# A change to a kernel

A Trainium2 kernel in raw Bass. Each change is traced through the code before it is run; then its result is given, and at the end why.

## The inputs

From the reference program:

~~~python
kernel_name = 'mk_macaron_d4_jaxref_r8_46a4c3'
~~~

The reference program's inputs, by name, type and shape:

~~~text
L0_attn_x: float32 [2, 1024, 128]
L0_attn_log_A: float32 [128]
L0_attn_B_w: float32 [128, 128]
L0_attn_B_b: float32 [128]
L0_attn_C_w: float32 [128, 128]
L0_attn_C_b: float32 [128]
L0_ffn_cn_w1: float32 [128, 128]
L0_ffn_cn_b1: float32 [128]
L0_ffn_cn_w2: float32 [128, 64]
L0_ffn_cn_b2: float32 [64]
L0_ffn_cn_w3: float32 [64, 32]
L0_ffn_cn_b3: float32 [32]
L0_ffn_cn_w4: float32 [32, 1]
L0_ffn_cn_b4: float32 [1]
L0_ffn_gc_w1: float32 [128, 64]
L0_ffn_gc_b1: float32 [64]
L0_ffn_gc_w2: float32 [64, 32]
L0_ffn_gc_b2: float32 [32]
L0_ffn_gc_w3: float32 [32, 1]
L0_ffn_gc_b3: float32 [1]
L0_ffn_adaptive_range: float32 [1]
L1_attn_Wq: float32 [128, 128]
L1_attn_bq: float32 [128]
L1_attn_Wk: float32 [128, 128]
L1_attn_bk: float32 [128]
L1_attn_Wv: float32 [128, 128]
L1_attn_bv: float32 [128]
L1_attn_Wo: float32 [128, 128]
L1_attn_bo: float32 [128]
L1_ffn_router_w: float32 [128, 8]
L1_ffn_up_w: float32 [7, 128, 512]
L1_ffn_gate_w: float32 [7, 128, 512]
L1_ffn_down_w: float32 [7, 512, 128]
L1_ffn_shared_up_w: float32 [128, 512]
L1_ffn_shared_gate_w: float32 [128, 512]
L1_ffn_shared_down_w: float32 [512, 128]
L2_attn_norm_w: float32 [128]
L2_attn_norm_b: float32 [128]
L2_attn_qkv_w: float32 [384, 128]
L2_attn_qkv_b: float32 [384]
L2_attn_proj_w: float32 [128, 128]
L2_attn_proj_b: float32 [128]
L2_ffn_w1_w: float32 [512, 128]
L2_ffn_w1_s: float32 [512]
L2_ffn_w2_w: float32 [512, 128]
L2_ffn_w2_s: float32 [512]
L2_ffn_h1_w: float32 [512, 512]
L2_ffn_h1_s: float32 [512]
L2_ffn_h2_w: float32 [512, 512]
L2_ffn_h2_s: float32 [512]
L2_ffn_w3_w: float32 [128, 512]
L2_ffn_w3_s: float32 [128]
L3_attn_norm1_w: float32 [128]
L3_attn_norm2_w: float32 [128]
L3_attn_g_wq: float32 [128, 128]
L3_attn_g_kv_down: float32 [128, 32]
L3_attn_g_k_up: float32 [32, 32]
L3_attn_g_v_up: float32 [32, 32]
L3_attn_g_wo: float32 [128, 128]
L3_attn_l_wq: float32 [128, 128]
L3_attn_l_wk: float32 [128, 32]
L3_attn_l_wv: float32 [128, 32]
L3_attn_l_wo: float32 [128, 128]
L3_ffn_Wg: float32 [128, 32]
L3_ffn_W1: float32 [32, 128, 64]
L3_ffn_W2: float32 [32, 64, 128]
L3_ffn_W3: float32 [32, 128, 64]
L3_ffn_Ws1: float32 [128, 128]
L3_ffn_Ws2: float32 [128, 128]
L3_ffn_Ws3: float32 [128, 128]
~~~

## The kernel

This version passes the check below. Parts that the changes do not touch are left out, as marked.

~~~python
from contextlib import ExitStack
import numpy as np
import concourse.bass as bass
from concourse import mybir
ALU = mybir.AluOpType
ACT = mybir.ActivationFunctionType
AX = mybir.AxisListType
F32 = mybir.dt.float32
BF16 = mybir.dt.bfloat16
U16 = mybir.dt.uint16
I32 = mybir.dt.int32
P = 128
D = 128
NB, T = 2, 1024
N = NB * T
NT = N // P
CH = 512
NC = N // CH
TPC = CH // P
LN_EPS = 1e-5
def columns(widths):
    at, out = 0, {}
# ... lines 23 to 26 left out
ROW = D + 1
# ... lines 28 to 42 left out
class Steps:
    def __init__(self, eng, sem):
        self.eng, self.sem, self.n = eng, sem, 0
# ... lines 46 to 53 left out
class Core:
    def __init__(self, nc, ctx):
        self.nc, self.ctx = nc, ctx
        self.stage_sems = []
        self.x = self.sb(ctx, "x", [P, NT, D])
        self.xn_row = self.sb(ctx, "xn_row", [P, NT, ROW])
        self.xn = self.xn_row[:, :, 0:D]
        self.xnT = self.sb(ctx, "xnT", [P, N])
        self.stats = self.sb(ctx, "stats", [P, NT, 6])
        self.meanvar = self.sb(ctx, "meanvar", [P, NT, 2])
        self.rstd = self.sb(ctx, "rstd", [P, NT])
        self.zero = self.sb(ctx, "zero", [P, 8 * ROW])
        self.spare = self.sb(ctx, "spare", [P, NT + 8])
        self.mhalf = self.sb(ctx, "mhalf", [P, NT])
        self.const = self.sb(ctx, "const", [P, CONST_W])
        self.psum = ctx.enter_context(nc.psum_tensor("psum", [P, 8, CH], F32))
    def sb(self, ctx, name, shape, dt=F32):
        return ctx.enter_context(self.nc.sbuf_tensor(name, shape, dt))
# ... lines 72 to 75 left out
    def sem(self, ctx, name):
        s = self.nc.alloc_semaphore(name, num=self.first_stage_sem + len(self.stage_sems))
        self.stage_sems.append(s)
        return s
    def block(self, ctx):
        sems, self.stage_sems = self.stage_sems, []
        def close():
            self.nc.all_engine_barrier(sems_to_clear=range(sems[0].num, sems[-1].num + 1))
            for s in sems:
# ... lines 85 to 90 left out
class LayerNorm:
    BANKS = (6, 7)
    def __init__(self, core, ctx, tag, x_in=None, banks=BANKS, ahead=0):
        self.k = core
        self.banks = banks
        self.ahead = ahead
        self.x_in = x_in
        self.var_ready = core.sem(ctx, tag + "var_ready")
        self.eps_added = core.sem(ctx, tag + "eps_added")
        self.rstd_ready = core.sem(ctx, tag + "rstd_ready")
        self.stat_step = core.sem(ctx, tag + "stat_step")
        self.xn_ready = core.sem(ctx, tag + "xn_ready")
        self.turned = core.sem(ctx, tag + "turned")
        self.xnT_ready = core.sem(ctx, tag + "xnT_ready")
# ... lines 105 to 114 left out
    def normalise(self, v, c):
        k = self.k
        v.wait_ge(self.var_ready, TPC * (c + 1 - self.ahead))
        v.wait_ge(self.rstd_ready, c + 1 - self.ahead)
# ... lines 119 to 127 left out
    def pool(self, g):
        k = self.k
        for c in range(self.ahead, NC):
# ... lines 131 to 134 left out
            g.tensor_tensor(k.rstd[:, a:b], k.rstd[:, a:b], k.mhalf[:, a:b], ALU.pow).then_inc(self.rstd_ready, 1)
# ... lines 136 to 148 left out
class Ahead:
    def __init__(self, core, ctx, tag, src, dst, behind=None):
        self.k, self.src, self.dst, self.behind = core, src, dst, behind
        self.stat_step = core.sem(ctx, tag + "stat_step")
        self.var_ready = core.sem(ctx, tag + "var_ready")
        self.eps_added = core.sem(ctx, tag + "eps_added")
        self.rstd_ready = core.sem(ctx, tag + "rstd_ready")
        self.xn_ready = core.sem(ctx, tag + "xn_ready")
# ... lines 157 to 166 left out
    def normalise(self, v, c):
        k = self.k
        v.wait_ge(self.var_ready, TPC * (c + 1))
        v.wait_ge(self.rstd_ready, c + 1)
        for t in range(TPC * c, TPC * (c + 1)):
            v.tensor_scalar(self.dst[:, t, :], self.src[:, t, :], k.meanvar[:, t, 0:1], k.rstd[:, t:t + 1],
                            ALU.subtract, ALU.mult).then_inc(self.xn_ready, 1)
    def pool(self, g, c):
# ... lines 175 to 179 left out
        g.tensor_tensor(k.rstd[:, a:b], k.rstd[:, a:b], k.mhalf[:, a:b], ALU.pow).then_inc(self.rstd_ready, 1)
def first_loads(core, sp, dram, loads):
    def chunk(c):
        rows = dram["x"][c * CH:(c + 1) * CH, :].rearrange("(t p) d -> p t d", p=P)
        sp.dma_start(core.x[:, TPC * c:TPC * (c + 1), :], rows).then_inc(core.x_in[c], 16)
# ... lines 185 to 187 left out
    tile, name, sem = loads[0]
# ... lines 189 to 191 left out
def later_loads(core, sp, dram, loads, sorted_x, routed_y, cleared):
    for tile, name, sem in loads[1:]:
        sp.dma_start(tile, dram[name]).then_inc(sem, 16)
    sp.wait_ge(core.zero_set, 1)
    for call in range(2):
        for rows in (sorted_x[call], routed_y[call][0:sorted_x[call].shape[0], :]):
            K, W = rows.shape[0] // (8 * P), 8 * rows.shape[1]
            zeros = core.zero[:, 0:W].unsqueeze(1).broadcast_to([P, K, W])
            sp.dma_start(rows.rearrange("(k p r) w -> p k (r w)", p=P, r=8), zeros).then_inc(cleared, 16)
def coupling_stage(core, w0, w0_in, tag, loading=None):
    nc = core.nc
    CYCLES, LAYERS = 3, 4
    SUMS = 1.0 / T
    HALF = P // 2
    def w(name, rows=P):
        a, n = L0_COLS[name]
        return w0[0:rows, a:a + n]
    with ExitStack() as ctx:
        ln = LayerNorm(core, ctx, tag, core.x_in if loading else None)
# ... lines 211 to 262 left out
        def _(v):
# ... lines 264 to 270 left out
                s.chain(v.tensor_reduce(behind[:, :], core.c("earlier"), AX.X, ALU.add))
# ... lines 272 to 279 left out
            for b in range(NB):
                v.wait_ge(ln.xnT_ready, NC // NB * (b + 1))
                v.tensor_reduce(ctx_sum[:, b:b + 1], core.xnT[:, b * T:(b + 1) * T], AX.X, ALU.add).then_inc(sum_ready, 1)
# ... lines 283 to 305 left out
        def _(pe):
# ... lines 307 to 310 left out
            for cyc in range(CYCLES):
# ... lines 312 to 314 left out
                for layer, name, rows, cols, ctx_name, ctx_rows, ctx_cols, ctx_in in (
# ... lines 316 to 324 left out
                    for c in range(NC):
                        pe.wait_ge(hid_ready, cyc * (3 * NC) + (layer - 1) * NC + c + 1)
                        pe.matmul(core.psum[0:cols, 4 * ((layer + 1) % 2) + c, :], w(name, rows), hid[layer - 1][:, c, :],
# ... lines 328 to 335 left out
        def _(act):
# ... lines 337 to 349 left out
            for cyc in range(CYCLES):
                for layer, rows, bias in ((0, 128, "cn_b1"), (1, 64, "cn_b2"), (2, 128, "cn_b3")):
                    for c in range(NC):
                        act.wait_ge(pe_out, cyc * (LAYERS * NC) + layer * NC + c + 1)
                        act.activation(hid[layer][:, c, :], core.psum[0:rows, 4 * ((layer + 1) % 2) + c, :], ACT.Gelu,
                                       bias=w(bias, rows)).then_inc(hid_ready, 1)
# ... lines 356 to 360 left out
def scan_stage(core, w0, tag):
    nc = core.nc
    CPB = T // CH
    def w(name, rows=P):
        a, n = L0_COLS[name]
        return w0[0:rows, a:a + n]
    with ExitStack() as ctx:
        ln = LayerNorm(core, ctx, tag)
# ... lines 369 to 425 left out
def top1_stage(core, ahead, w1, w1_in, dram_experts, sorted_x, routed_y, cleared, scattered, returned, call, tag):
# ... lines 427 to 430 left out
    BLOCKS = (N + (E - 1) * (P - 1)) // P
    SHARED, EARLY = NC * HT, 6
    LATE = SHARED - EARLY
    GROUPS = [range(0, 2)] + [range(k, k + 4) for k in range(2, BLOCKS, 4)]
    group_of = {k: i for i, ks in enumerate(GROUPS) for k in ks}
# ... lines 436 to 438 left out
    with ExitStack() as ctx:
        ln = LayerNorm(core, ctx, tag, ahead=ahead)
# ... lines 441 to 458 left out
        rows = core.sb(ctx, tag + "rows", [P, BLOCKS, ROW])
# ... lines 460 to 464 left out
        upper = core.sb(ctx, tag + "upper", [P, 2, CH])
# ... lines 466 to 501 left out
        def _(sp):
# ... lines 503 to 507 left out
            for i, ks in enumerate(GROUPS):
                sp.dma_start(rows[:, ks[0]:ks[-1] + 1, :], blocks_x[:, ks[0]:ks[-1] + 1, :]).then_inc(rows_in[i], 16)
# ... lines 510 to 514 left out
        def _(g):
            ln.pool(g)
            for n in range(EARLY):
                g.wait_ge(silu_ready, n + 1)
                g.wait_ge(upper_ready, n + 1)
                g.tensor_tensor(hid[:, n // HT, n % HT, :], silu[:, n % 2, :], upper[:, n % 2, :], ALU.mult).then_inc(early_ready, 1)
# ... lines 521 to 532 left out
        def _(act):
            def gate(n):
# ... lines 535 to 538 left out
                if n < EARLY:
                    act.wait_ge(up_pe, n + 1)
                    act.activation(upper[:, n % 2, :], core.psum[:, UP[n % 2], :], ACT.Copy).then_inc(upper_ready, 1)
# ... lines 542 to 564 left out
        def _(pe):
# ... lines 566 to 602 left out
            def turn(k):
# ... lines 604 to 606 left out
                pe.transpose(core.psum[:, TURN, 0:P], rows[:, k, 0:D], core.c("ident")).then_inc(turn_pe, 1)
# ... lines 608 to 670 left out
        def _(v):
# ... lines 672 to 711 left out
            def multiply(n, dst):
                v.wait_ge(silu_ready, n + 1)
                v.wait_ge(up_pe, n + 1)
                v.tensor_tensor(dst, silu[:, n % 2, :], core.psum[:, UP[n % 2], :], ALU.mult).then_inc(hid_ready, 1)
# ... lines 716 to 719 left out
            def numbers(i):
                ks = GROUPS[i]
                v.wait_ge(rows_in[i], 16)
                number, spare = rows[:, ks[0]:ks[-1] + 1, D], core.spare[:, ks[0]:ks[-1] + 1]
                s.chain(v.scalar_tensor_tensor(unused[:, 0:len(ks)], number, 0.0, spare, ALU.is_equal, ALU.mult))
                v.tensor_tensor(token[:, ks[0]:ks[-1] + 1], number, unused[:, 0:len(ks)], ALU.add).then_inc(token_ready, 1)
# ... lines 726 to 757 left out
def mlp_stage(core, w2, w2_in, tag, ahead, norms):
# ... lines 759 to 763 left out
    with ExitStack() as ctx:
        ln = LayerNorm(core, ctx, tag, ahead=ahead)
# ... lines 766 to 790 left out
        def _(act):
# ... lines 792 to 801 left out
            with act.Fori(0, NC) as c:
                for layer, dst, scale in ((0, h1, "sh1"), (1, h2, "sh2")):
                    for j in range(HT):
                        n = layer * HT + j
                        act.wait_ge(hid_pe, c * GELUS + n + 1)
                        act.activation(dst[:, j, :], core.psum[:, HID[n % 2], :], ACT.Gelu, scale=w(scale, j)).then_inc(gelu_ready, 1)
# ... lines 808 to 868 left out
class Norm:
    BANKS = (6, 7)
    def __init__(self, core, ctx, tag, src, dst, rms=False, eps=LN_EPS, ahead=0):
        self.ahead = ahead
        self.k, self.src, self.dst, self.rms, self.eps = core, src, dst, rms, eps
        self.square = core.sb(ctx, tag + "square", [P, NT])
        self.stat_step = core.sem(ctx, tag + "stat_step")
        self.var_ready = core.sem(ctx, tag + "var_ready")
        self.pool_step = core.sem(ctx, tag + "pool_step")
        self.rstd_ready = core.sem(ctx, tag + "rstd_ready")
        self.xn_ready = core.sem(ctx, tag + "xn_ready")
        self.turned = core.sem(ctx, tag + "turned")
        self.xnT_ready = core.sem(ctx, tag + "xnT_ready")
# ... lines 882 to 889 left out
    def normalise(self, v, c):
        k = self.k
        v.wait_ge(self.var_ready, TPC * (c + 1 - self.ahead))
        v.wait_ge(self.rstd_ready, c + 1 - self.ahead)
        for t in range(TPC * c, TPC * (c + 1)):
            if self.rms:
                ins = v.tensor_scalar(self.dst[:, t, :], self.src[:, t, :], k.rstd[:, t:t + 1], None, ALU.mult)
            else:
                ins = v.tensor_scalar(self.dst[:, t, :], self.src[:, t, :], k.meanvar[:, t, 0:1], k.rstd[:, t:t + 1],
# ... lines 899 to 906 left out
    def pool(self, g):
        k = self.k
        s = Steps(g, self.pool_step)
        for c in range(self.ahead, NC):
# ... lines 911 to 918 left out
            g.tensor_tensor(r, r, k.mhalf[:, a:b], ALU.pow).then_inc(self.rstd_ready, 1)
    def tensor(self, pe, c):
# ... lines 921 to 923 left out
        for t in range(TPC):
            if c >= self.ahead:
                pe.wait_ge(self.xn_ready, TPC * (c - self.ahead) + t + 1)
            ins = pe.transpose(k.psum[:, self.BANKS[c % 2], t * P:(t + 1) * P], self.dst[:, TPC * c + t, :], k.c("ident"))
        ins.then_inc(self.turned, 1)
    def scalar(self, act, c, gain=1.0, bias=0.0):
        k = self.k
        act.wait_ge(self.turned, c + 1)
        act.activation(k.xnT[:, c * CH:(c + 1) * CH], k.psum[:, self.BANKS[c % 2], :], ACT.Identity, bias=bias, scale=gain).then_inc(self.xnT_ready, 1)
def norm_stage(core, tag):
    with ExitStack() as ctx:
        ln = Norm(core, ctx, tag, core.x, core.xn)
        block = core.block(ctx)
        @block.gpsimd
        def _(g):
            ln.pool(g)
        @block.vector
        def _(v):
            ln.vector(v)
# ... lines 943 to 958 stand in the diff
                sp.wait_ge(self.spilled[i][odd], 16 * chunks // 2)
    def load(self, sp, n):
        slot = n % self.ring
        sem = self.stack_in[slot]
        for half in range(HALVES):
            load_queries(sp, self.scratch, n, lambda i: self.qs[part_rows(i), slot, half, :, :].rearrange("r h t -> r (h t)"), half, sem)
        k = self.scratch[1].rearrange("p b (g d h) t -> d p (b g) (h t)", d=HD, h=GROUP)
        if self.scratch[1].shape[2] == P:
            load_keys(sp, k[:, :, n, :], lambda i: self.ks[part_rows(i), slot, :, :].rearrange("r h t -> r (h t)"), sem)
        else:
            head = n % GPB
            load_keys(sp, k[:, :, n // GPB, head * T:(head + 1) * T], lambda i: self.ks[part_rows(i), slot, :], sem)
class Split:
    PARTS = 3
    def __init__(self, core, ctx, tag, rows, stacks):
        self.k, self.rows, self.scratch, self.stacks = core, rows, stacks.scratch, stacks
        self.parts, self.spilled = stacks.parts, stacks.spilled
        self.rest = [core.sb(ctx, f"{tag}rest{i}", [r, CH]) for i, r in enumerate(rows)]
# ... lines 977 to 982 stand in the diff
        return 2 * ((self.PARTS - 1) * c + p - 1) + i + 1
    def scalar(self, act, c, sources):
        for p in range(self.PARTS):
            for i, source in enumerate(sources):
                if p == 0:
                    act.wait_ge(self.heads_pe, 2 * c + i + 1)
                    if c >= 2:
                        act.wait_ge(self.spilled[i][c % 2], 16 * (c // 2))
                else:
                    act.wait_ge(self.rest_ready, self.left(c, p, i))
                    source = self.rest[i][:, :]
                act.activation(self.parts[i][:, p, c % 2, :], source, ACT.Copy).then_inc(self.part_ready, 1)
    def vector(self, v, c, sources):
        for p in range(1, self.PARTS):
            for i, source in enumerate(sources):
# ... lines 998 to 1000 left out
                elif c:
                    v.wait_ge(self.rest_ready, self.left(c - 1, self.PARTS - 1, i))
                v.tensor_tensor(self.rest[i][:, :], source if p == 1 else self.rest[i][:, :], self.parts[i][:, p - 1, c % 2, :],
                                ALU.subtract).then_inc(self.rest_ready, 1)
    def read(self, pe, c):
        pe.wait_ge(self.rest_ready, self.left(c, 1, 1))
        pe.wait_ge(self.part_ready, self.parted(c, 0, 1))
    def sync(self, sp, c, i):
        b, at = divmod(c * CH, T)
        sp.wait_ge(self.part_ready, self.parted(c, self.PARTS - 1, i))
        if i == 0:
            dst = self.scratch[0][:, b, at // CH, :, :].rearrange("p r t -> r p t")
        else:
            dst = self.scratch[1][:, b, :, at:at + CH].rearrange("p r t -> r p t")
        sp.dma_start(dst, self.parts[i][:, :, c % 2, :]).then_inc(self.spilled[i][c % 2], 16)
    def sync_all(self, sp):
        half = NC // NB
        for c in range(half):
# ... lines 1019 to 1024 stand in the diff
                self.sync(sp, c, i)
            if c < NC - 1:
                for n in range(1, AHEAD):
                    self.stacks.load(sp, n)
HEADS, HD = 16, 8
GROUP = 4
def rope_project_stage(core, w3, w3_in, v_all, stacks, tag):
    nc = core.nc
    QK = 2 * 2 * D
    def w(name, rows=P):
        a, n = L1_COLS[name]
        return w3[0:rows, a:a + n]
    with ExitStack() as ctx:
        ln = LayerNorm(core, ctx, tag)
        sp_ = Split(core, ctx, tag, (P, P), stacks)
        cosed = core.sb(ctx, tag + "cosed", [P, 2 * D])
        sined = core.sb(ctx, tag + "sined", [P, 2 * D])
        heads = core.sb(ctx, tag + "heads", [P, 2, 2, D])
        qk_pe = core.sem(ctx, tag + "qk_pe")
        qk = core.sb(ctx, tag + "qk", [P, QK])
        biased = core.sem(ctx, tag + "biased")
        cos_step = core.sem(ctx, tag + "cos_step")
        heads_ready = core.sem(ctx, tag + "heads_ready")
        turned = core.sem(ctx, tag + "turned_qk")
        block = core.block(ctx)
        QK_BANK, V_BANK, T_BANK = (0, 1), (2, 3), (4, 5, 6, 7)
        def turned_bank(c, i):
            return core.psum[:, T_BANK[2 * (c % 2) + i], :]
# ... lines 1053 to 1058 stand in the diff
        @block.tensor
        def _(pe):
            pe.wait_ge(w3_in, 16)
            for c in range(NC):
                ln.tensor(pe, c)
            def turn(t):
                c = t // TPC
                if t % TPC == 0 and c >= 2:
                    sp_.read(pe, c - 2)
                elif t == TPC:
                    pe.wait_ge(ln.xnT_ready, NC)
                pe.wait_ge(heads_ready, t + 1)
                for i in range(2):
                    ins = pe.transpose(turned_bank(c, i)[:, (t % TPC) * P:(t % TPC + 1) * P], heads[:, t % 2, i, :], core.c("ident"))
                    if t % TPC == TPC - 1:
                        ins.then_inc(sp_.heads_pe, 1)
# ... lines 1075 to 1088 left out
        def _(act):
# ... lines 1090 to 1092 left out
            for c in range(NC):
                sp_.scalar(act, c, [turned_bank(c, i) for i in range(2)])
        @block.vector
        def _(v):
            v.wait_ge(w3_in, 16)
            ln.vector(v)
            def table(name, t):
                a, n = L1_COLS[name]
                tab = w3[:, a + (t % (T // P)) * HD:a + (t % (T // P)) * HD + HD]
                return tab.unsqueeze(1).unsqueeze(3).broadcast_to([P, 2 * HEADS // GROUP, HD, GROUP])
            def grouped(a):
                return a.rearrange("p (g d h) -> p g d h", d=HD, h=GROUP)
            for t in range(NT):
# ... lines 1106 to 1117 left out
                if t >= 2:
                    u = t - 2
                    v.wait_ge(turned, u // TPC * (TPC - 1) + min(u % TPC + 1, TPC - 1))
                    if u // TPC * TPC + TPC - 1 == u:
                        v.wait_ge(sp_.heads_pe, 2 * (u // TPC + 1))
                v.tensor_tensor(heads[:, t % 2, :, :].rearrange("p i f -> p (i f)"), cosed[:, :], sined[:, :], ALU.add).then_inc(heads_ready, 1)
                if t % TPC == 1 and t > TPC:
                    sp_.vector(v, t // TPC - 1, [turned_bank(t // TPC - 1, i) for i in range(2)])
            sp_.vector(v, NC - 1, [turned_bank(NC - 1, i) for i in range(2)])
KT = T // P
SCALE = HD ** -0.5
GPB = HEADS // GROUP
GROUPS = NB * GPB
HALVES = T // CH
KPH = KT // HALVES
def causal_blocks():
    out = []
    for half in range(HALVES):
# ... lines 1136 to 1139 left out
    return out
def heads_of(wide):
    n = 1 if 2 * wide > CH else CH // wide
    return n
def load_queries(sp, scratch, n, rows_of, half, sem):
    for i in range(Split.PARTS):
        q = scratch[0][i, n // GPB, half, n % GPB * GROUP * HD:(n % GPB + 1) * GROUP * HD, :]
        q = q.rearrange("(d h) t -> d (h t)", h=GROUP).unsqueeze(1).broadcast_to([HD, Split.PARTS, GROUP * CH])
        sp.dma_start(rows_of(i), q).then_inc(sem, 16)
def load_keys(sp, k, rows_of, sem):
    for i in range(Split.PARTS):
        sp.dma_start(rows_of(i), k).then_inc(sem, 16)
def part_rows(i):
    return slice(i * Split.PARTS * HD, (i + 1) * Split.PARTS * HD)
# ... lines 1154 to 1161 stand in the diff
    PROBS = 4
    LAG = 2
    SLOTS = 3
    MAX_BANK = (3, 4, 5)
    O_BANK = (6, 7)
    CHAIN = G * KPH
    blocks = causal_blocks()
    BLOCKS = len(blocks)
    units = []
    first_unit = []
    for b, (half, kt, at, wide, diagonal) in enumerate(blocks):
        first_unit.append(len(units))
        n = heads_of(wide)
        units += [(b, h0, n) for h0 in range(0, G, n)]
# ... lines 1176 to 1192 left out
    for n in range(GROUPS):
        for half in range(HALVES):
# ... lines 1195 to 1215 left out
    with ExitStack() as ctx:
        qs, ks, stack_in = stacks.qs, stacks.ks, stacks.stack_in
        vslot = core.sb(ctx, tag + "vslot", [P, 2, KT, G, 32])
        probs = core.sb(ctx, tag + "probs", [P, PROBS, G, CH])
        o = core.sb(ctx, tag + "o", [P, HALVES, CH])
        otok = core.sb(ctx, tag + "otok", [P, NT, D])
        sums = core.sb(ctx, tag + "sums", [P, KPH, G])
        most = core.sb(ctx, tag + "most", [P, HALVES + 1, G, KPH])
        bias = core.sb(ctx, tag + "bias", [P, D])
        left = core.sb(ctx, tag + "left", [CHAIN, HALVES, P])
        rest = core.sb(ctx, tag + "rest", [CHAIN, 2, P])
        most_parts = core.sb(ctx, tag + "most_parts", [CHAIN, HALVES, PARTS, P], BF16)
# ... lines 1228 to 1233 left out
        max_in = [core.sem(ctx, f"{tag}max_in{half}") for half in range(HALVES)]
# ... lines 1235 to 1246 left out
        oT_pe = core.sem(ctx, tag + "oT_pe")
        oT_ready = core.sem(ctx, tag + "oT_ready")
        y_pe = core.sem(ctx, tag + "y_pe")
        y_added = core.sem(ctx, tag + "y_added")
        following = norms(ctx)
        block = core.block(ctx)
        SPLITS = 2 * PARTS - 1
        def mask(name):
            a, n = MASK_COLS[name]
            return masks[:, a:a + n]
        def first_of_half(u):
            return (0, A_UNITS).index(u) if u in (0, A_UNITS) else None
        @block.sync
        def _(sp):
# ... lines 1261 to 1267 stand in the diff
                stacks.load(sp, n)
            for n in range(GROUPS):
                if n >= 1 and RING <= n + 1 < GROUPS:
                    sp.wait_ge(score_pe, (n - 1) * UNITS)
                    stacks.load(sp, n + 1)
                maximum(n, 0)
                maximum(n, 1)
        @block.gpsimd
        def _(g):
            s = Steps(g, set_up)
            s.chain(g.memset(vslot[:, :, :, :, :], 0.0))
            s.chain(g.memset(vslot[:, :, :, :, HD:HD + 1], 1.0))
            def values_in(n):
                if n >= 2:
# ... lines 1282 to 1285 left out
            def split(n, half, item):
                g.wait_ge(max_read, item + 1)
                if n:
                    g.wait_ge(max_in[half], PARTS * 16 * n)
                done = (2 * n + half) * SPLITS
                part = left[:, half, :]
                for p in range(PARTS):
                    g.tensor_copy(most_parts[:, half, p, :], part).then_inc(split_step, 1)
                    if p < PARTS - 1:
# ... lines 1295 to 1304 left out
            for c in range(NC):
                tiles = slice(TPC * c, TPC * (c + 1))
# ... lines 1307 to 1321 left out
        def _(pe):
# ... lines 1323 to 1329 left out
            def max_unit(i, n, unit):
                qt, lo, hi, h0, heads = unit
                pe.wait_ge(stack_in[n % RING], STACK * (n // RING + 1))
# ... lines 1333 to 1335 left out
                for k, hh in enumerate(range(h0, h0 + heads)):
                    end = k == heads - 1
                    ins = pe.matmul(bank[:, k * wide:(k + 1) * wide], qs[0:ROWS, n % RING, qt // KPH, hh, qt % KPH * P:(qt % KPH + 1) * P], ks[0:ROWS, n % RING, hh, lo:hi],
# ... lines 1339 to 1354 left out
            def scores(n, u):
# ... lines 1356 to 1360 left out
                if u == (0, A_UNITS)[half]:
                    pe.wait_ge(max_in[half], PARTS * 16 * (n + 1))
# ... lines 1363 to 1365 left out
                for i in range(heads):
                    hh = h0 + i
                    ins = pe.matmul(bank[:, i * wide:(i + 1) * wide], ks[:, n % RING, hh, kt * P:(kt + 1) * P], qs[:, n % RING, half, hh, at - half * CH:at - half * CH + wide],
# ... lines 1369 to 1434 left out
        def _(act):
            def exps(n, u):
                b, h0, heads = units[u]
                half, kt, at, wide, diagonal = blocks[b]
                count = n * UNITS + u
                if u == first_unit[b] and n * BLOCKS + b >= PROBS:
                    act.wait_ge(pv_pe, n * BLOCKS + b - PROBS + 1)
                act.wait_ge(score_pe, count + 1)
                src = core.psum[:, count % SLOTS, 0:heads * wide].rearrange("p (h q) -> p h q", q=wide)
                act.activation(probs[:, (n * BLOCKS + b) % PROBS, h0:h0 + heads, 0:wide], src, ACT.Exp, scale=SCALE).then_inc(probs_ready, 1)
            def copy_o(n, half):
                act.wait_ge(pv_pe, n * BLOCKS + LAST_OF_HALF[half] + 1)
                if n:
                    act.wait_ge(o_turned, 2 * (n - 1) + half + 1)
# ... lines 1449 to 1455 stand in the diff
                act.activation(core.xnT[:, c * CH:(c + 1) * CH], core.psum[:, bank, :], ACT.Copy).then_inc(oT_ready, 1)
            for n in range(GROUPS):
                for b in range(BLOCKS):
                    for u in range(first_unit[b], first_unit[b + 1]):
                        exps(n, u)
                    if b == COPY_A:
                        copy_o(n, 0)
                    if b == COPY_B and n:
                        copy_o(n - 1, 1)
                    if (n, b) in PROJECT:
                        c, half = PROJECT[n, b]
                        copy_turned(c, O_BANK[half])
            copy_o(GROUPS - 1, 1)
            copy_turned(NC - 1, O_BANK[1])
        @block.vector
        def _(v):
            def max_unit(i, n, unit):
                qt, lo, hi, h0, heads = unit
                half = qt // KPH
                row = half if lo == 0 else HALVES
# ... lines 1476 to 1478 left out
                if i == last_max[n, 1]:
                    v.wait_ge(max_read, i + 1)
                    v.tensor_tensor(most[:, 1, :, :], most[:, 1, :, :], most[:, HALVES, :, :], ALU.max).then_inc(combined, 1)
# ... lines 1482 to 1491 left out
            def normalise(n, half):
# ... lines 1493 to 1499 left out
                dst = otok[:, t0:t0 + KPH, a:a + G * HD].rearrange("p t (h d) -> p t h d", d=HD)
                v.tensor_tensor(dst, turned[:, :, :, 0:HD], sums[:, :, :].unsqueeze(3).broadcast_to([P, KPH, G, HD]), ALU.mult).then_inc(o_ready, 1)
            def add(c, bank):
                v.wait_ge(y_pe, c + 1)
                v.wait_ge(bias_added, c + 1)
                tiles = slice(TPC * c, TPC * (c + 1))
# ... lines 1506 to 1530 left out
def attend_causal_stage(core, masks, masks_in, v_all, stacks, w_out, w_out_in, out, tag):
    nc = core.nc
    PARTS = Split.PARTS
    ROWS = PARTS ** 2 * HD
    G = GROUP
    RING = 3
    STACK = (HALVES + 1) * PARTS * 16
    PROBS = 4
# ... lines 1539 to 1542 left out
    BLOCKS = len(blocks)
    units = []
    first_unit = []
    for b, (half, kt, at, wide, diagonal) in enumerate(blocks):
# ... lines 1547 to 1557 left out
    with ExitStack() as ctx:
        qs, ks, stack_in = stacks.qs, stacks.ks, stacks.stack_in
        vslot = core.sb(ctx, tag + "vslot", [P, 2, KT, 32])
        probs = core.sb(ctx, tag + "probs", [P, PROBS, G, CH])
        o = core.sb(ctx, tag + "o", [P, HALVES, CH])
# ... lines 1563 to 1591 left out
        def _(sp):
            stacks.landed(sp, NC)
            for n in range(AHEAD, GROUPS):
                if n >= RING:
                    sp.wait_ge(score_pe, (n - RING + 1) * UNITS)
                stacks.load(sp, n)
# ... lines 1598 to 1609 left out
        def _(pe):
            pe.wait_ge(w_out_in, 16)
            def scores(n, u):
# ... lines 1613 to 1615 left out
                if u == 0:
                    pe.wait_ge(stack_in[n % RING], STACK * (n // RING + 1))
                if count >= SLOTS:
                    pe.wait_ge(probs_ready, count - SLOTS + 1)
                for hh in range(h0, h0 + heads):
                    bank, off = place(hh, heads, wide, count % SLOTS)
                    end = hh == h0 + heads - 1 or place(hh + 1, heads, wide, count % SLOTS)[0] != bank
                    ins = pe.matmul(core.psum[:, bank, off:off + wide], ks[:, n % RING, kt * P:(kt + 1) * P],
                                    qs[:, n % RING, half, hh, at - half * CH:at - half * CH + wide], start=off == 0, stop=end, skip_group_check=True)
# ... lines 1625 to 1713 left out
        def _(v):
# ... lines 1715 to 1723 left out
            def normalise(n, half):
# ... lines 1725 to 1731 left out
                dst = otok[:, t0:t0 + KPH, a:a + G * HD].rearrange("p t (h d) -> p t h d", d=HD)
                v.tensor_tensor(dst, turned[:, :, :, 0:HD], sums[:, :, :].unsqueeze(3).broadcast_to([P, KPH, G, HD]), ALU.mult).then_inc(o_ready, 1)
# ... lines 1734 to 1736 left out
            def add(c, bank):
                v.wait_ge(y_pe, c + 1)
                tiles = slice(TPC * c, TPC * (c + 1))
# ... lines 1740 to 1759 left out
def attend_band_stage(core, masks, masks_in, v_all, stacks, window, w_out, w_out_in, out, also, tag):
    nc = core.nc
    PARTS = Split.PARTS
    ROWS = PARTS ** 2 * HD
    G = GROUP
    RING = 4
    STACK = (HALVES + 1) * PARTS * 16
    PROBS = 4
# ... lines 1768 to 1773 left out
    with ExitStack() as ctx:
        qs, ks, stack_in = stacks.qs, stacks.ks, stacks.stack_in
        vslot = core.sb(ctx, tag + "vslot", [P, 2, KT, 32])
        probs = core.sb(ctx, tag + "probs", [P, PROBS, G, WIDE])
        o = core.sb(ctx, tag + "o", [P, HALVES, CH])
# ... lines 1779 to 1798 left out
        def width(kt):
            return min(T, kt * P + WIDE) - kt * P
        @block.sync
        def _(sp):
            stacks.landed(sp, NC)
            for n in range(AHEAD, GROUPS):
                if n >= RING:
                    sp.wait_ge(score_pe, (n - RING + 1) * KT)
                stacks.load(sp, n)
# ... lines 1808 to 1818 left out
        def _(pe):
            def scores(n, kt):
                count = n * KT + kt
                if kt == 0:
                    pe.wait_ge(stack_in[n % RING], STACK * (n // RING + 1))
# ... lines 1824 to 1826 left out
                for hh in range(G):
                    bank, at = 2 * (count % SLOTS) + hh // 2, hh % 2 * WIDE
                    edge = min(kt * P + wide, (kt // KPH + 1) * CH)
                    for lo, hi in ((kt * P, edge), (edge, kt * P + wide)):
                        if lo < hi:
                            ins = pe.matmul(core.psum[:, bank, at + lo - kt * P:at + hi - kt * P], ks[:, n % RING, kt * P:(kt + 1) * P],
                                            qs[:, n % RING, lo // CH, hh, lo % CH:lo % CH + hi - lo],
# ... lines 1834 to 1888 left out
        def _(act):
# ... lines 1890 to 1894 left out
            for n in range(GROUPS):
                for kt in range(KT):
# ... lines 1897 to 1902 left out
                    dst = probs[:, count % PROBS, :, 0:wide].rearrange("p (b h) q -> p b h q", b=2)
                    act.activation(dst, src, ACT.Exp, scale=SCALE).then_inc(probs_ready, 1)
# ... lines 1905 to 1913 left out
        def _(v):
            def normalise(n, half):
# ... lines 1916 to 1922 left out
                dst = otok[:, t0:t0 + KPH, a:a + G * HD].rearrange("p t (h d) -> p t h d", d=HD)
                v.tensor_tensor(dst, turned[:, :, :, 0:HD], sums[:, :, :].unsqueeze(3).broadcast_to([P, KPH, G, HD]), ALU.mult).then_inc(o_ready, 1)
# ... lines 1925 to 1928 left out
            for c in range(NC):
                tiles = slice(TPC * c, TPC * (c + 1))
# ... lines 1931 to 1943 left out
            for c in range(NC):
                v.wait_ge(y_pe, c + 1)
                tiles = slice(TPC * c, TPC * (c + 1))
                y = core.psum[:, 2 + c % 2, :].rearrange("p (t d) -> p t d", d=D)
                v.tensor_tensor(out[:, tiles, :], out[:, tiles, :], y, ALU.add).then_inc(y_added, 1)
def channels_stage(core, w4, w4_in, xr, tag, norms):
    nc = core.nc
    SCALE = 1.0 / T ** 0.5
    KT = T // P
    S_BANK, M_BANK = (4, 5), (6, 7)
    def w(name, rows=P):
        a, n = L2A_COLS[name]
        return w4[0:rows, a:a + n]
    with ExitStack() as ctx:
        last = LayerNorm(core, ctx, tag + "x_", ahead=NC - 1)
        ln = Norm(core, ctx, tag, core.xn, xr, ahead=NC - 1)
# ... lines 1960 to 1982 left out
        def _(g):
            last.pool(g)
            ln.pool(g)
            for c in range(NC):
                if c == NC - 1:
                    g.wait_ge(last.xn_ready, TPC)
                tiles = slice(TPC * c, TPC * (c + 1))
# ... lines 1990 to 1996 left out
        def _(pe):
# ... lines 1998 to 2004 left out
            for c in range(NC):
# ... lines 2006 to 2011 left out
                for t in range(TPC * c, TPC * (c + 1)):
                    if t >= 2:
                        pe.wait_ge(qk_ready, t - 1)
                    dst = core.psum[:, t % 2, 0:2 * D]
                    pe.matmul(dst, core.xnT[:, t * P:(t + 1) * P], w("qkT"), start=True, stop=True).then_inc(qk_pe, 1)
# ... lines 2017 to 2022 left out
            for c in range(NC):
# ... lines 2024 to 2028 left out
                for t in range(TPC):
                    dst = core.psum[:, c % 2, t * P:(t + 1) * P]
                    ins = pe.matmul(dst, vT[:, c * CH + t * P:c * CH + (t + 1) * P], mixed[:, b, :], start=True, stop=True)
# ... lines 2032 to 2047 left out
        def _(v):
# ... lines 2049 to 2068 left out
            for c in range(NC):
                tiles = slice(TPC * c, TPC * (c + 1))
# ... lines 2071 to 2079 left out
def top4_stage(core, ahead, w5, w5_in, dram_experts, dram_factor, tag):
# ... lines 2081 to 2095 left out
    with ExitStack() as ctx:
        ln = LayerNorm(core, ctx, tag, banks=(0, 1), ahead=ahead)
# ... lines 2098 to 2109 left out
        before = core.sb(ctx, tag + "before", [P, P])
# ... lines 2111 to 2115 left out
        upper = core.sb(ctx, tag + "upper", [P, 2, CH])
# ... lines 2117 to 2149 left out
        def _(g):
# ... lines 2151 to 2156 left out
            for n in range(EARLY):
# ... lines 2158 to 2161 left out
                g.tensor_tensor(prod[:, n % PRODS, :], silu[:, n % 2, :], upper[:, n % 2, :], ALU.mult).then_inc(early_ready, 1)
        @block.sync
        def _(sp):
# ... lines 2165 to 2178 left out
            for t in range(TPC):
                rows = dram_factor.rearrange("e (c t q) -> t e c q", t=TPC, q=P)[t]
                sp.dma_start(rows, turned[t * E:(t + 1) * E, :, :]).then_inc(factor_stored, 16)
# ... lines 2182 to 2190 left out
        def _(act):
            def evacuate(n):
# ... lines 2193 to 2196 left out
                if n < EARLY:
                    act.wait_ge(up_pe, n + 1)
                    act.activation(upper[:, n % 2, :], core.psum[:, u_bank(n), :], ACT.Copy).then_inc(upper_ready, 1)
# ... lines 2200 to 2297 left out
            v.tensor_tensor(before[:, :], core.c("earlier"), core.c("ones"), ALU.subtract).then_inc(before_set, 1)
# ... lines 2299 to 2359 left out
def gqa_project_stage(core, w5, w5_in, v_all, stacks, kind, tag):
# ... lines 2361 to 2364 left out
    VW = KV * HD
    LATENT = 32
    def w(name, rows=P):
        a, n = L3_COLS[name]
        return w5[0:rows, a:a + n]
    with ExitStack() as ctx:
        xr = core.sb(ctx, tag + "xr", [P, NT, D])
        ln = Norm(core, ctx, tag, core.xn, xr, rms=True, eps=EPS)
        sp_ = Split(core, ctx, tag, (P, VW), stacks)
# ... lines 2374 to 2381 left out
        slope = core.sb(ctx, tag + "slope", [P, TPC, HN])
        latent_pe = core.sem(ctx, tag + "latent_pe")
        latent_ready = core.sem(ctx, tag + "latent_ready")
        qkv_pe = core.sem(ctx, tag + "qkv_pe")
        v_ready = core.sem(ctx, tag + "v_ready")
        cos_step = core.sem(ctx, tag + "cos_step")
        dve_step = core.sem(ctx, tag + "dve_step")
        mean_ready = core.sem(ctx, tag + "mean_ready")
        root_ready = core.sem(ctx, tag + "root_ready")
        heads_ready = core.sem(ctx, tag + "heads_ready")
        block = core.block(ctx)
        QKV_BANK, T_BANK = (0, 1, 2, 3), (4, 5)
        LAT_BANK = T_BANK
        turned = [core.psum[0:n, bank, :] for n, bank in zip((D, VW), T_BANK)]
# ... lines 2396 to 2401 stand in the diff
        @block.tensor
        def _(pe):
            pe.wait_ge(w5_in, 16)
            for c in range(NC):
                ln.tensor(pe, c)
            if kind == "g":
                for c in range(NC):
                    pe.wait_ge(ln.xnT_ready, c + 1)
                    if c >= 2:
                        pe.wait_ge(latent_ready, c - 1)
                    pe.matmul(core.psum[0:LATENT, LAT_BANK[c % 2], :], w("g_down"), core.xnT[:, c * CH:(c + 1) * CH],
                              start=True, stop=True).then_inc(latent_pe, 1)
            def turn(c):
                pe.wait_ge(heads_ready, c + 1)
                if c:
                    sp_.read(pe, c - 1)
                for i, (a, n) in enumerate(((0, D), (D, VW))):
                    for t in range(TPC):
                        ins = pe.transpose(core.psum[0:n, T_BANK[i], t * P:(t + 1) * P], heads[:, c % 2, t, a:a + n], core.c("ident"))
                    ins.then_inc(sp_.heads_pe, 1)
# ... lines 2422 to 2442 left out
        def _(act):
# ... lines 2444 to 2450 left out
            for t in range(NT):
# ... lines 2452 to 2456 left out
                if t % TPC == 2 and t > TPC:
                    sp_.scalar(act, t // TPC - 1, turned)
            sp_.scalar(act, NC - 1, turned)
        @block.vector
        def _(v):
# ... lines 2462 to 2464 left out
            def table(name, t):
                a, n = L3_COLS[kind + name]
                tab = w5[:, a + (t % (T // P)) * HD:a + (t % (T // P)) * HD + HD]
                return tab.unsqueeze(1).unsqueeze(3).broadcast_to([P, HN // GROUP, HD, GROUP])
            def grouped(a):
                return a.rearrange("p (g d h) -> p g d h", d=HD, h=GROUP)
            def by_head(a):
                return a.rearrange("p t (g d h) -> p (t g) h d", d=HD, h=GROUP)
            def per_head(a):
                return a.rearrange("p t (g h) -> p (t g) h", h=GROUP)
            def split(c):
                v.wait_ge(sp_.heads_pe, 2 * c + 2)
                sp_.vector(v, c, turned)
            for c in range(NC):
                for k in range(TPC):
# ... lines 2480 to 2484 left out
                    for dst, a, name in ((cosed, 0, "cos"), (sined, QK, "sin")):
                        v.tensor_tensor(grouped(dst[:, k, :]), grouped(ps[:, a:a + QK]), table(name, t), ALU.mult).then_inc(cos_step, 1)
# ... lines 2487 to 2500 left out
                h4 = hc.rearrange("p t (g d h) -> p (t g) d h", d=HD, h=GROUP)
                v.tensor_tensor(h4, h4, per_head(root[:, :, :]).unsqueeze(2).broadcast_to([P, TPC * HN // GROUP, HD, GROUP]), ALU.mult).then_inc(heads_ready, 1)
# ... lines 2503 to 2514 left out
def build(nc, dram, dram_out):
    with ExitStack() as ctx:
        core = Core(nc, ctx)
# ... lines 2518 to 2528 left out
        loads = [(w0[:, :], "w0", w0_in), (w1[:, :], "w1", w1_in), (w3[:, :], "w3", w3_in), (masks[:, :].bitcast(U16), "masks", masks_in),
                 (w2[:, :], "w2", w2_in), (w4[:, :], "w4", w4_in), (w5[:, :], "w5", w5_in)]
        scratch = [nc.dram_tensor("scratch_q", (Split.PARTS, NB, HALVES, P, CH), BF16, kind="Internal").ap(),
                   nc.dram_tensor("scratch_k", (Split.PARTS, NB, P, T), BF16, kind="Internal").ap()]
        scratch3 = [scratch[0], nc.dram_tensor("scratch_k3", (Split.PARTS, NB, 4 * HD, T), BF16, kind="Internal").ap()]
        sems = {tag: Stacks.semaphores(core, tag, ring) for tag, ring in (("a1_", 3), ("ga_", 3), ("la_", 4))}
        def part(tile, cols):
            def of(name, rows=P):
                a, n = cols[name]
                return tile[0:rows, a:a + n]
            return of
        w3_, w5_ = part(w3, L1_COLS), part(w5, L3_COLS)
        BLOCKS = N // P + 6
        sorted_x = [nc.dram_tensor(f"sorted_x{call}", ((BLOCKS + 2) * P, ROW), F32, kind="Internal").ap() for call in range(2)]
        routed_y = [nc.dram_tensor(f"routed_y{call}", (N + P + BLOCKS * P, D), F32, kind="Internal").ap() for call in range(2)]
        cleared = core.weight_sem(ctx, "cleared")
        core.x_in = [core.weight_sem(ctx, f"x_in{c}") for c in range(NC)]
        core.const_in = core.weight_sem(ctx, "const_in")
        core.zero_set = core.weight_sem(ctx, "zero_set")
        core.mhalf_set = core.weight_sem(ctx, "mhalf_set")
        core.numbered = core.weight_sem(ctx, "numbered")
        def only(tag):
            return lambda ctx: [Ahead(core, ctx, tag, core.x, core.xn)]
        coupling_stage(core, w0, w0_in, "c1_", (lambda sp: first_loads(core, sp, dram, loads), lambda sp: later_loads(core, sp, dram, loads, sorted_x, routed_y, cleared)))
        scan_stage(core, w0, "s_")
        coupling_stage(core, w0, w0_in, "c2_")
# ... lines 2555 to 2561 stand in the diff
        with ExitStack() as xctx:
            xr = core.sb(xctx, "h_xr", [P, NT, D])
            def both(ctx):
                first = Ahead(core, ctx, "f1_n_", core.x, core.xn)
                return [first, Ahead(core, ctx, "f1_r_", core.xn, xr, first)]
            mlp_stage(core, w2, w2_in, "f1_", 0, both)
            channels_stage(core, w4, w4_in, xr, "h_", only("h_n_"))
        mlp_stage(core, w2, w2_in, "f2_", 1, only("f2_n_"))
        factors = nc.dram_tensor("factors", (32, N), F32, kind="Internal").ap()
        top4_stage(core, NC - 1, w5, w5_in, dram["experts3"], factors, "t1_")
        norm_stage(core, "n2_")
        for kind in "gl":
# ... lines 2574 to 2580 stand in the diff
                else:
                    attend_band_stage(core, masks, masks_in, v_all, stacks, 32, w5_("l_o"), w5_in, core.x, core.xn, "la_")
        top4_stage(core, 0, w5, w5_in, dram["experts3"], factors, "t2_")
        store_stage(core, dram_out, loads)
def packed(cols, width, parts):
    out = np.zeros((P, width), np.float32)
    for name, a in parts.items():
        at, w = cols[name]
        a = np.asarray(a)
        if a.ndim == 1:
            a = a[:, None] if w == 1 else np.broadcast_to(a[None, :], (P, w))
        out[:a.shape[0], at:at + a.shape[1]] = a
    return out
def bfloat16_bits(constants):
    return np.ascontiguousarray(constants, dtype=np.float32).view(np.uint16)[:, 1::2]
def laid_out(i):
# ... lines 2597 to 2599 left out
    for dst, src, sign in ((0, 2, 1), (1, 3, -1), (2, 0, -1), (3, 1, 1)):
        twist[src * q:(src + 1) * q, dst * q:(dst + 1) * q] = sign * np.eye(q)
# ... lines 2602 to 2608 left out
    a["w0"] = packed(L0_COLS, L0_W, {
# ... lines 2610 to 2614 left out
        "range": rep(i["L0_ffn_adaptive_range"]), "B_wT": i["L0_attn_B_w"].T, "C_wT": i["L0_attn_C_w"].T,
        "C_b": rep(i["L0_attn_C_b"]), "log_A": i["L0_attn_log_A"], "B_b": i["L0_attn_B_b"]})
    def hidden(w, shared):
        both = np.concatenate([w, shared[None]])
# ... lines 2619 to 2623 left out
    def half_turned(wT):
        return np.roll(wT.reshape(-1, HEADS, HD), HD // 2, axis=2).reshape(wT.shape)
    def rope_tables(base, interleaved):
        f32 = np.float32
        inv = f32(1.0) / np.power(f32(base), np.arange(0, HD, 2, dtype=f32) / f32(HD))
        angle = np.arange(T, dtype=f32)[:, None] * inv[None, :].astype(f32)
        cos, sin = np.cos(angle), np.sin(angle)
        if interleaved:
            both = [np.stack(z, axis=-1).reshape(T, HD) for z in ((cos, cos), (-sin, sin))]
        else:
            both = [np.concatenate(z, axis=-1) for z in ((cos, cos), (-sin, sin))]
        return [z.reshape(T // P, P, HD).transpose(1, 0, 2).reshape(P, -1) for z in both]
    cos, sin = rope_tables(10000.0, False)
    def grouped(w):
        return w.reshape(w.shape[0], -1, GROUP, HD).swapaxes(2, 3).reshape(w.shape)
    wq, wk, wv, wo = (i[f"L1_attn_W{n}"].T for n in "qkvo")
# ... lines 2640 to 2649 left out
    a["ones"] = bfloat16_bits(np.ones((Split.PARTS, T)))
    def tiles(wT):
        return wT.reshape(-1, P, wT.shape[1]).transpose(1, 0, 2).reshape(P, -1)
# ... lines 2653 to 2659 left out
    def turned(z):
        return z.reshape(z.shape[0], -1, 2)[:, :, ::-1].reshape(z.shape)
# ... lines 2662 to 2668 left out
    qkvT, qkv_b = i["L2_attn_qkv_w"].T, i["L2_attn_qkv_b"]
    a["w4"] = packed(L2A_COLS, L2A_W, {
        "qkT": qkvT[:, :256], "vT": qkvT[:, 256:], "projT": i["L2_attn_proj_w"].T, "qk_b": qkv_b[:256], "proj_b": i["L2_attn_proj_b"],
        "v_b": qkv_b[256:], "norm_w": i["L2_attn_norm_w"], "norm_b": i["L2_attn_norm_b"]})
    def per_tile(s):
        return s.reshape(-1, P).T
    a["w2"] = packed(L2_COLS, L2_W, {
        "w1T": i["L2_ffn_w1_w"].T, "w2T": i["L2_ffn_w2_w"].T, "h1T": tiles(i["L2_ffn_h1_w"].T), "h2T": tiles(i["L2_ffn_h2_w"].T),
        "w3T": tiles(i["L2_ffn_w3_w"].T), "s3": rep(i["L2_ffn_w3_s"]), "s1": per_tile(i["L2_ffn_w1_s"]), "s2": per_tile(i["L2_ffn_w2_s"]),
        "sh1": per_tile(i["L2_ffn_h1_s"]), "sh2": per_tile(i["L2_ffn_h2_s"])})
    return {k: np.ascontiguousarray(v) for k, v in a.items()}
def kernel(**inputs):
# ... lines 2681 to 2684 left out
    dram = {k[:-5]: nc.dram_tensor(k, v.shape, mybir.dt.from_np(v.dtype), kind="ExternalInput").ap() for k, v in arrays.items()}
    out = nc.dram_tensor("out_dram", (NB, T, D), F32, kind="ExternalOutput").ap()
# ... lines 2687 to 2689 left out
~~~

## The check

Each version is built for the chip and then run in the instruction-level simulator with its race detector on. The run must end, and the outputs must be finite and agree with the reference within bounds. A version can fail by a data race, a semaphore race, a deadlock, NaN or inf, wrong values, a read of memory that it has not written, or a refusal by the build. The simulator fills memory that was never written with NaN and refuses most reads of bytes that still belong to an earlier tile.

## Change 1, to the kernel above

~~~diff
--- before.py
+++ after.py
@@ -943,16 +943,23 @@
 AHEAD = 3
 class Stacks:
     PARTS = 3
-    def __init__(self, core, ctx, tag, sems, scratch, rows, q_rows, key_shape, ring):
+    GUARDS = slice(96, 96 + PARTS)
+    def __init__(self, core, ctx, tag, sems, scratch, rows, key_shape, ring):
         self.scratch, self.ring = scratch, ring
         self.spilled, self.stack_in = sems
         self.parts = [core.sb(ctx, f"{tag}parts{i}", [r, self.PARTS, 2, CH], BF16) for i, r in enumerate(rows)]
-        self.qs = core.sb(ctx, tag + "qs", [q_rows, ring, HALVES, GROUP, CH], BF16)
-        self.ks = core.sb(ctx, tag + "ks", [q_rows, ring] + key_shape, BF16)
+        self.qs = core.sb(ctx, tag + "qs", [P, ring, HALVES, GROUP, CH], BF16)
+        self.ks = core.sb(ctx, tag + "ks", [P, ring] + key_shape, BF16)
     @staticmethod
     def semaphores(core, tag, ring):
         spilled = [[core.weight_sem(core.ctx, f"{tag}spilled{i}{odd}") for odd in range(2)] for i in range(2)]
         return spilled, [core.weight_sem(core.ctx, f"{tag}stack_in{s}") for s in range(ring)]
+    def blank(self, g, blanked):
+        upper = slice(P // 2, P)
+        k = self.ks[upper, :, :, :].rearrange("r s h t -> r (s h t)") if len(self.ks.shape) == 4 else self.ks[upper, :, :].rearrange("r s t -> r (s t)")
+        g.memset(self.qs[upper, :, :, :, :].rearrange("r s f h t -> r (s f h t)").bitcast(F32), 0.0).then_inc(blanked, 1)
+        g.wait_ge(blanked, 1)
+        g.memset(k.bitcast(F32), 0.0).then_inc(blanked, 1)
     def landed(self, sp, chunks):
         for i in range(2):
             for odd in range(2):
@@ -977,6 +984,7 @@
         self.heads_pe = core.sem(ctx, tag + "heads_pe")
         self.part_ready = core.sem(ctx, tag + "part_ready")
         self.rest_ready = core.sem(ctx, tag + "rest_ready")
+        self.blanked = core.sem(ctx, tag + "blanked")
     def parted(self, c, p, i):
         return 2 * (self.PARTS * c + p) + i + 1
     def left(self, c, p, i):
@@ -1019,6 +1027,7 @@
             for i in range(2):
                 self.sync(sp, c, i)
         self.stacks.landed(sp, half)
+        sp.wait_ge(self.blanked, 2)
         self.stacks.load(sp, 0)
         for c in range(half, NC):
             for i in range(2):
@@ -1053,6 +1062,8 @@
         @block.gpsimd
         def _(g):
             ln.pool(g)
+            g.wait_ge(ln.rstd_ready, NC)
+            stacks.blank(g, sp_.blanked)
         @block.sync
         def _(sp):
             sp_.sync_all(sp)
@@ -1154,8 +1165,8 @@
 def attend_guarded_stage(core, masks, masks_in, v_all, stacks, ones, w_out, w_out_in, b_out, out, tag, norms):
     nc = core.nc
     PARTS = Split.PARTS
-    ROWS = PARTS ** 2 * HD
-    KROWS = ROWS + PARTS
+    GUARDS = Stacks.GUARDS
+    ROWS = GUARDS.start
     G = GROUP
     RING = 3
     STACK = (HALVES + 1) * PARTS * 16
@@ -1261,7 +1272,7 @@
             def maximum(n, half):
                 sp.wait_ge(split_step, (2 * n + half + 1) * SPLITS)
                 for p in range(PARTS):
-                    dst = qs[ROWS + p:ROWS + p + 1, n % RING, half, :, :].rearrange("r h (k q) -> r (h k) q", q=P)
+                    dst = qs[GUARDS.start + p:GUARDS.start + p + 1, n % RING, half, :, :].rearrange("r h (k q) -> r (h k) q", q=P)
                     sp.dma_start(dst, most_parts[:, half, p, :]).then_inc(max_in[half], 16)
             stacks.landed(sp, NC)
             for n in range(AHEAD, RING):
@@ -1449,7 +1460,7 @@
                 act.activation(o[:, half, :], core.psum[:, O_BANK[half], :], ACT.Copy).then_inc(o_copied, 1)
             act.wait_ge(bias_pe, 1)
             act.activation(bias[:, :], core.psum[:, O_BANK[1], 0:D], ACT.Copy).then_inc(bias_ready, 1)
-            dst = ks[ROWS:KROWS, :, :, :].rearrange("r s h t -> r (s h) t").bitcast(U16)
+            dst = ks[GUARDS, :, :, :].rearrange("r s h t -> r (s h) t").bitcast(U16)
             act.dma_start(dst, ones.unsqueeze(1).broadcast_to([PARTS, RING * G, T])).then_inc(ones_in, 16)
             def copy_turned(c, bank):
                 act.wait_ge(oT_pe, c + 1)
@@ -2396,6 +2407,8 @@
         @block.gpsimd
         def _(g):
             ln.pool(g)
+            g.wait_ge(ln.rstd_ready, NC)
+            stacks.blank(g, sp_.blanked)
         @block.sync
         def _(sp):
             sp_.sync_all(sp)
@@ -2555,7 +2568,7 @@
         top1_stage(core, 0, w1, w1_in, dram["experts1"], sorted_x[0], routed_y[0], cleared, scattered, returned, 0, "m1_")
         with ExitStack() as actx:
             v_all = core.sb(actx, "a1_v_all", [P, NT, D])
-            stacks = Stacks(core, actx, "a1_", sems["a1_"], scratch, (P, P), Stacks.PARTS ** 2 * HD + Stacks.PARTS, [GROUP, T], 3)
+            stacks = Stacks(core, actx, "a1_", sems["a1_"], scratch, (P, P), [GROUP, T], 3)
             rope_project_stage(core, w3, w3_in, v_all, stacks, "p1_")
             attend_guarded_stage(core, masks, masks_in, v_all, stacks, dram["ones"], w3_("o"), w3_in, (w3_("ones", 1), w3_("o_b", 1)), core.x, "a1_", only("a1_n_"))
         top1_stage(core, NC - 1, w1, w1_in, dram["experts1"], sorted_x[1], routed_y[1], cleared, scattered, returned, 1, "m2_")
@@ -2574,7 +2587,7 @@
             with ExitStack() as actx:
                 v_all = core.sb(actx, kind + "_v_all", [P, NT, 32])
                 tag, ring = (("ga_", 3), ("la_", 4))[kind == "l"]
-                stacks = Stacks(core, actx, tag, sems[tag], scratch3, (P, 4 * HD), Stacks.PARTS ** 2 * HD, [T], ring)
+                stacks = Stacks(core, actx, tag, sems[tag], scratch3, (P, 4 * HD), [T], ring)
                 gqa_project_stage(core, w5, w5_in, v_all, stacks, kind, kind + "p_")
                 if kind == "g":
                     attend_causal_stage(core, masks, masks_in, v_all, stacks, w5_("g_o"), w5_in, core.xn, "ga_")
~~~

### Trace

1. Hunks in order.
- Stacks: `GUARDS = slice(96, 96 + PARTS)` is added. `qs` and `ks` become `P` rows instead of `q_rows`. `blank` is new: two GpSimd memsets of rows 64 to 127, counted on `blanked`.
- Split: new stage semaphore `blanked`.
- `sync_all`: `sp.wait_ge(self.blanked, 2)` stands before `self.stacks.load(sp, 0)`.
- rope and gqa gpsimd blocks: after `ln.pool(g)` come a wait on `rstd_ready` for `NC` and `stacks.blank`.
- guarded stage: `ROWS` goes from 72 to 96 and `KROWS` disappears. The guard rows of `qs` (`maximum`) and `ks` (ones) move from 72..74 to 96..98.
- build: both `Stacks(...)` calls lose the row count.

2. Names and arguments. `GUARDS` is built in the class body after `PARTS = 3`, so it is slice(96, 99). The new signature is `core, ctx, tag, sems, scratch, rows, key_shape, ring`. The calls pass `"a1_", sems["a1_"], scratch, (P, P), [GROUP, T], 3` and `tag, sems[tag], scratch3, (P, 4 * HD), [T], ring`, which agree position by position. `KROWS` appeared in the printed code only in the ones line, which now uses `GUARDS`. The scores operand was already `ks[:, n % RING, hh, ...]`. A use in an omitted line cannot be seen and is not assumed.

3. Space. Does raising 75 or 72 rows to 128 cost SBUF? The size per partition of `qs` is ring·2·4·512·2 bytes, which is 24,576 for ring 3, before and after. The row count is the partition dimension and an allocation reserves its bytes on all 128 partitions, so nothing grows.

4. Operands of `blank`. `upper` is slice(64, 128): start partition 64, 64 partitions. For a1, `qs[upper, ...]` flattens 3·2·4·512 = 12288 bf16, contiguous, and `bitcast(F32)` gives 6144 fp32. `ks` has shape [128, 3, 4, 1024], four dims, so the first branch flattens 12288. For ga, `ks` is [128, 3, 1024] and the second branch gives 3072 bf16, 1536 fp32. For la, ring 4: `qs` 16384 and `ks` 4096, both even. Row starts are whole fp32 words. GpSimd writes SBUF only, never PSUM, so the engine is allowed. Zero in fp32 is two bf16 zeros. The operands are sound as printed.

5. Semaphore values of `blanked`. The constructor of `Split` runs before `core.block(ctx)` in both stages, so the semaphore falls in the range cleared at close. First memset: 0 to 1. `g.wait_ge(blanked, 1)` holds GpSimd until that completes. Second memset: 1 to 2. The sync engine waits for 2, so both memsets have landed, since completion of a GpSimd write means its data is in SBUF. There is only one incrementing engine, and the two increments are ordered by the wait. Could different increments meet a wait? No: value 2 is reached only by the second memset.

6. The `rstd_ready` wait. `LayerNorm(core, ctx, tag)` has `ahead=0`. `pool` runs `range(self.ahead, NC)`, with NC = 2048/512 = 4, and each pass ends with `.then_inc(self.rstd_ready, 1)`, so the total is 4 and the wait for 4 is met. The gqa `Norm(..., rms=True, eps=EPS)` also has `ahead=0` and its loop ends with the same increment, four in all. Can this close a cycle? `ln.pool` feeds the vector engine, which feeds everything else; GpSimd waits only on its own final increment, and `blank` waits on nothing but itself. The sync wait comes after `landed(sp, half)`, whose spills depend on normalisation, which does not need loads. No cycle.

7. Loads against memsets. `part_rows(i)` gives 0:24, 24:48, 48:72, so rows 64..71 are written by both `blank` and `load`. Is load 0 ordered? The sync queue waits `blanked` 2 before issuing it. Loads 1 and 2 (the first trip, c = 2, which is below NC − 1) are issued later on the same queue, after that wait. Loads 3 and up are issued in the attend stage, after the stage's all-engine barrier. So zeros never land over a load, and no pair is unordered. Every caller of `sync_all` in the printed text, rope and gqa, calls `blank`, so neither waits for nothing.

8. Are all contraction rows written? Scores in the guarded stage contract 128 rows of `ks` and `qs`.
- 0..71: three loads per slot, behind `stack_in`.
- 72..95: zero in both, all ring slots, since `blank` covers the whole ring.
- 96..98: zero first, then ones in `ks` and the maximum parts in `qs`.
- 99..127: zero in both.

The extra products are 0·0, so the sums keep their values and no NaN enters. In the causal and band stages `ks[:, ...]` and `qs[:, ...]` take rows 72..127 as zero in both, so nothing is added there either. This includes la's slot 3, whose upper half is blanked even though its first load comes in the attend stage.

9. The maximum pass. `qs[0:ROWS, ...]` is now 0:96, which is 72 data rows plus 24 zero rows. Guard rows stay outside: a stale guard from group n − 3 in the slot does not enter. Does the maximum DMA race with it? It writes partitions 96..98, the read covers 0..95; these are disjoint. The ones DMA to `ks[96:99]` against the maximum's `ks` read of rows below 96 is disjoint likewise. A 96-row operand starting at partition 0 is legal.

10. Guard ordering across ring reuse. `maximum(0, 0)` waits `split_step` 5 and writes slot 0 rows 96, 97, 98; scores at their half's first unit wait `max_in[half]` for 9·... corrected: `PARTS * 16 * (n + 1)`, which is 48 for n = 0, from three DMAs of 16. These counts do not change. For n = 3, slot 0 again: load 3 stands behind `score_pe` at 2·UNITS when n is 2, so scores of groups 0 and 1 are over, and `maximum(3, ...)` follows it on the queue. The guard row for group 0 has no reader left.

11. The ones and blank writes on the same `ks` rows. `blank` runs in the rope block, ones in the guarded block; the close barrier between them, and the sync wait on 2 before that, order them. The ones destination is [3, 12, 1024] and the source `broadcast_to([PARTS, RING * G, T])` matches. The wait on `ones_in` by scores is in omitted lines and is not altered by the diff.

12. Earlier tenants. The `qs`/`ks` bytes are allocated in `actx` before the rope stage; previous stages closed with an all-engine barrier, so the GpSimd memset meets no older reader.

13. Weighing. No fault was met. The riskiest new access is the memset of rows 64..71, which loads also write; `sp.wait_ge(self.blanked, 2)` before `self.stacks.load(sp, 0)` closes it. The remaining doubt is an omitted line that still names `KROWS` or the builder's handling of the widening bitcast. The forecast is a pass.

Verdict before the run: it passes the check (chance of passing: 88 in 100).

### Result

The version passed the check. It also gave the right result on a Trainium2 chip.

## Why change 1 passed

A near version failed with a data race:

~~~text
RaceCondition: Serialization hazard (Pool instruction with Q7 core 4 writing SBUF partitions 64-79 then Pool instruction with Q7 core 0 writing SBUF partitions 64-79): the earlier instruction is Pool instruction #90 and engine Pool is only synchronized with Pool instructions through #89 when the current instruction issues; two Q7 cores both reading, or both writing, the same 16 SBUF partitions at the same time can corrupt data and hang the Pool engine (seen on trn2 hardware). Make the Pool engine wait for the earlier instruction's completion before it issues the current one.
Earlier instruction:
[cut]
~~~

From that version to this one:

~~~diff
--- before.py
+++ after.py
@@ -959,4 +959,5 @@
         k = self.ks[upper, :, :, :].rearrange("r s h t -> r (s h t)") if len(self.ks.shape) == 4 else self.ks[upper, :, :].rearrange("r s t -> r (s t)")
         g.memset(self.qs[upper, :, :, :, :].rearrange("r s f h t -> r (s f h t)").bitcast(F32), 0.0).then_inc(blanked, 1)
+        g.wait_ge(blanked, 1)
         g.memset(k.bitcast(F32), 0.0).then_inc(blanked, 1)
     def landed(self, sp, chunks):
@@ -1062,4 +1063,5 @@
         def _(g):
             ln.pool(g)
+            g.wait_ge(ln.rstd_ready, NC)
             stacks.blank(g, sp_.blanked)
         @block.sync
@@ -2406,4 +2408,5 @@
         def _(g):
             ln.pool(g)
+            g.wait_ge(ln.rstd_ready, NC)
             stacks.blank(g, sp_.blanked)
         @block.sync
~~~

The easiest place to break is the first memset of `blank`, issued on Pool right after `ln.pool(g)`. The last instruction of `pool` writes `k.rstd[:, a:b]` over 128 partitions from start 0, so Q7 core 4 writes partitions 64-79. The memset's operand `self.qs[upper, ...]` starts at partition 64, so there core 0 writes 64-79. The bytes differ, but the 16 partitions are the same and two cores write them.

The Trainium skill's GPSIMD page says consecutive Pool instructions are no barrier between cores. That two writes to the same 16 partitions are a hazard comes from the message.

`g.wait_ge(ln.rstd_ready, NC)` closes it. `LayerNorm` and `Norm` here have `ahead=0`, so four `pow` instructions each add 1 and the value 4 means the last has completed.

The near version lacked that line in both gpsimd blocks. Its message reads "Q7 core 4 writing SBUF partitions 64-79 then Pool instruction with Q7 core 0" and says Pool is synchronized only through #89 while #90 is the earlier one. Likely #90 is the last `pow` of the rope stage, which runs first. The added `g.wait_ge(blanked, 1)` separates two memsets that both start at 64 and so share a core map; this message does not show a need for it.

The trace in hindsight. The outcome was right, but no step tested the real risk. Step 6 showed that `rstd_ready` reaches 4 and closes no cycle, without asking what the wait protects; step 13 named rows 64..71 against loads as riskiest instead.

False: step 10, "`score_pe` at 2·UNITS when n is 2": `(n - 1) * UNITS` gives 1·UNITS, so only group 0's scores are over, not "groups 0 and 1". Slot 0 needs only group 0, so the conclusion stands. Step 8, "three loads per slot": `load` issues nine DMAs, six for queries and three for keys. Step 2, "only in the ones line": `KROWS` also stood in its definition, which the diff removes.

Step 6 relied partly on left-out lines of `pool`. The pass settles the doubts about `KROWS` and the bitcast.

To carry over. When a Pool instruction whose operand starts at another partition is added behind an existing Pool instruction, map each one's Q7 cores from its own start partition. Where different cores write the same 16 partitions, check for a wait on the earlier one's completion, even if the bytes differ.
